# A change to a kernel

A Trainium2 kernel in Tile for eight cores. Each change is traced through the code before it is run; then its result is given, and at the end why.

## The inputs

From the reference program:

~~~python
kernel_name = 'mk_macaron_d1_jaxref_r8_fdc081'
_drawn_inputs = setup_float32
def setup_float32(seed: int=0):
    np.random.seed(seed)
    _w = jnp.asarray
    def _L0_attn_setup():
        import jax, jax.numpy as jnp
        import numpy as np
        EMBED_DIM = 128
        NUM_HEADS = 16
        HEAD_DIM = EMBED_DIM // NUM_HEADS
        MASKED = True
        key = jax.random.key(0)
        ks = jax.random.split(key, 9)
        B, S, E = (4, 256, EMBED_DIM)
        sc = 1.0 / np.sqrt(E)
        return {'x': jax.random.normal(ks[0], (B, S, E), jnp.float32), 'wq': jax.random.normal(ks[1], (E, E), jnp.float32) * sc, 'bq': jax.random.normal(ks[2], (E,), jnp.float32) * 0.02, 'wk': jax.random.normal(ks[3], (E, E), jnp.float32) * sc, 'bk': jax.random.normal(ks[4], (E,), jnp.float32) * 0.02, 'wv': jax.random.normal(ks[5], (E, E), jnp.float32) * sc, 'bv': jax.random.normal(ks[6], (E,), jnp.float32) * 0.02, 'wo': jax.random.normal(ks[7], (E, E), jnp.float32) * sc, 'bo': jax.random.normal(ks[8], (E,), jnp.float32) * 0.02}
    _L0_attn_in = _L0_attn_setup()
    def _L0_ffn_setup():
        import jax, jax.numpy as jnp
        import numpy as np
        N_EXP = 8
        TOP_K = 2
        CAPACITY_FACTOR = 1.25
        key = jax.random.key(0)
        ks = jax.random.split(key, 5)
        B, T, D = (4, 128, 128)
        H = 4 * D
        E = N_EXP
        x = jax.random.normal(ks[0], (B, T, D), jnp.float32)
        gate_w = jax.random.normal(ks[1], (D, E), jnp.float32) * 0.02
        c_fc = jax.random.normal(ks[2], (E, D, H), jnp.float32) * 0.02
        fc_bias = jnp.zeros((E, 1, H), jnp.float32)
        c_proj = jax.random.normal(ks[3], (E, H, D), jnp.float32) * 0.02
        proj_bias = jnp.zeros((E, 1, D), jnp.float32)
        return dict(x=x, gate_w=gate_w, c_fc=c_fc, fc_bias=fc_bias, c_proj=c_proj, proj_bias=proj_bias)
    _L0_ffn_in = _L0_ffn_setup()
    _d = {'L0_attn_x': _L0_attn_in['x'], 'L0_attn_wq': _L0_attn_in['wq'], 'L0_attn_bq': _L0_attn_in['bq'], 'L0_attn_wk': _L0_attn_in['wk'], 'L0_attn_bk': _L0_attn_in['bk'], 'L0_attn_wv': _L0_attn_in['wv'], 'L0_attn_bv': _L0_attn_in['bv'], 'L0_attn_wo': _L0_attn_in['wo'], 'L0_attn_bo': _L0_attn_in['bo'], 'L0_ffn_gate_w': _L0_ffn_in['gate_w'], 'L0_ffn_c_fc': _L0_ffn_in['c_fc'], 'L0_ffn_fc_bias': _L0_ffn_in['fc_bias'], 'L0_ffn_c_proj': _L0_ffn_in['c_proj'], 'L0_ffn_proj_bias': _L0_ffn_in['proj_bias']}
    _x0 = _d['L0_attn_x']
    _d['L0_attn_x'] = jax.random.normal(jax.random.fold_in(jax.random.key(0), 1), (4, 1024, 128), dtype=_x0.dtype)
    del _x0
    return _d
def setup_float32(seed=0):
    import zlib
    import numpy as np
    out = dict(_drawn_inputs(seed))
    spreads = {'L0_ffn_fc_bias': (0.0, 0.452), 'L0_ffn_proj_bias': (0.0, 0.1)}
    factors = {'L0_attn_bq': 8.0, 'L0_attn_bk': 8.0, 'L0_attn_bo': 2.694}
    for name, (base, spread) in spreads.items():
        noise = np.random.default_rng([zlib.crc32(name.encode()), seed]).standard_normal(out[name].shape)
        drawn = base * np.exp(spread * noise) if base else spread * noise
        out[name] = jnp.asarray(drawn.astype(out[name].dtype))
    for name, factor in factors.items():
        out[name] = (out[name] * factor).astype(out[name].dtype)
    return out
def setup_inputs():
    return {k: jnp.asarray(v).astype(jnp.bfloat16) for k, v in setup_float32(0).items()}
~~~

## The kernel

This version passes the check below.

~~~python
import numpy as np
import ml_dtypes
import concourse.bass as bass
import concourse.tile as tile
from concourse import mybir
from concourse.kernels.custom_comms.operand import DstId, remote_transfer
from concourse.kernels.custom_comms.subchip_allgather import plan
from concourse.libnrt import PhysicalAddress, get_dma_mask_from_physical
BF = mybir.dt.bfloat16
F32 = mybir.dt.float32
AF = mybir.ActivationFunctionType
ALU = mybir.AluOpType
AX = mybir.AxisListType
CHIP = [list(range(8))]
CAP = 1280.0
EPS = 1e-5
SCALE = float(1.0 / np.sqrt(8.0))
LIM = 40.0 * 40.0 * 8.0
def input_shard_spec():
    return {"L0_attn_x": (("core_a", "core_b"), None, None)}
def _consts():
    bf = ml_dtypes.bfloat16
    i = np.arange(128)
    c = np.arange(64)
    per = np.zeros((8, 128, 64 + 128 + 8), np.float32)
    big = float(ml_dtypes.finfo(bf).max)
    for r in range(8):
        p, b = r % 2, r // 2
        m = np.zeros((128, 64), np.float32)
        m[:64] = c[:64, None] <= c[None, :]
        m[64:] = c[:64, None] <= c[None, :] - 1 + p
        per[r, :, 0:64] = m * big
        per[r, :, 64:192] = i[:, None] < i[None, :] + p
        per[r, :, 192:200] = (np.arange(8) // 2 < b)[None, :]
    sh = np.zeros((128, 128 * 3 + 4 + 16), np.float32)
    sh[:, 0:128] = np.eye(128)
    sh[:, 128:256] = np.eye(128)
    sh[127, 128:256] -= 1.0
    sh[:, 256:384] = i[:, None] < i[None, :]
    sh[:, 384:388] = i[:, None] // 8 % 4 == np.arange(4)[None, :]
    sh[:, 388:404] = i[:, None] // 8 == np.arange(16)[None, :]
    return per.astype(bf), sh.astype(bf)
def kernel(tc, ins, outs):
    from contextlib import ExitStack
    with ExitStack() as st:
        _kernel(tc, ins, outs[0], st)
def _kernel(tc, ins, out, st):
    from contextlib import ExitStack
    nc = tc.nc
    v, s, t, g = nc.vector, nc.scalar, nc.tensor, nc.gpsimd
    P = 128
    HALF = ((0, 1), (2, 3))
    per_np, sh_np = _consts()
    per_d = nc.inline_tensor(per_np, name="percore")
    sh_d = nc.inline_tensor(sh_np, name="shconst")
    pid = nc.sync.partition_id()
    vpid = v.partition_id()
    cp = st.enter_context(tc.sbuf_pool(name="cp", bufs=1))
    GA = cp.tile([P, 8, 64], BF, name="GA")
    GB = [cp.tile([P, 8, 32], BF, name=f"GB{h}") for h in (0, 1)]
    ko = [cp.tile([P, 2, 256], BF, name=f"ko{h}") for h in (0, 1)]
    every = [cp.tile([P, 2, 8, 128], BF, name=f"every{h}") for h in (0, 1)]
    cc = st.enter_context(
        tc.collective(replica_groups=CHIP, shared_outs=[x[:] for x in (GA, *GB, *ko, *every)], sems=9))
    wk = st.enter_context(tc.sbuf_pool(name="wk", bufs=2))
    ps = st.enter_context(tc.psum_pool(name="ps", bufs=1))
    st.enter_context(tc.manual_schedule())
    turn = {"big": 0, "bank": 0, "esp": 0}
    def big(nm, n=2):
        k = turn["big"] % n
        turn["big"] = k + 1
        return ps.tile([P, 2, 512], F32, name=nm, tag=f"d{k}", offset=4096 * k)
    def single(nm, k, shape=(P, 512), dt=F32):
        return ps.tile(list(shape), dt, name=nm, tag=f"b{k}", offset=2048 * k)
    def bank(nm, k=None):
        if k is None:
            k = 4 + turn["bank"]
            turn["bank"] ^= 1
        return single(nm, k, (P, 2, 2, 128))
    def small(nm, shape=(P, 512), dt=F32, tag="small"):
        return single(nm, {"cx": 6, "small": 7}[tag], shape, dt)
    xf = [cp.tile([P, 2, 2, 128], BF, name=f"xf{h}") for h in (0, 1)]
    def load_x(h):
        nc.sync.dma_start(
            out=xf[h][:], in_=ins["L0_attn_x"][0, 512 * h : 512 * h + 512].rearrange("(j i q) d -> i j q d", j=2, i=128, q=2))
    load_x(0)
    sh = cp.tile([P, 404], BF, name="sh")
    W1r = [cp.tile([P, 2, 512], BF, name=f"w1r{k}") for k in range(4)]
    W1 = cp.tile([P, 8, 512], BF, name="w1")
    W2 = [cp.tile([P, 2, 4, 128], BF, name=f"w2_{k}") for k in range(4)]
    gw = cp.tile([P, 8], BF, name="gw")
    per = cp.tile([P, 200], BF, name="per")
    b2 = cp.tile([P, 128], BF, name="b2")
    bcol = cp.tile([P, 3], BF, name="bcol")
    bo2 = cp.tile([P, 128], BF, name="bo2")
    borow = cp.tile([1, 128], BF, name="borow")
    wraw = cp.tile([P, 4, 128], BF, name="wraw")
    def load_w1(q, k):
        q.dma_start(out=W1r[k][:], in_=ins["L0_ffn_c_fc"][2 * k : 2 * k + 2].rearrange("e d h -> d e h"))
    rb = cp.tile([P, 6, 512], BF, name="rb")
    def load_row(q, k):
        q.dma_start(
            out=rb[:, 2 * k - 2 : 2 * k, :],
            in_=ins["L0_ffn_c_fc"][2 * k : 2 * k + 2, 127:128, :].rearrange("e o h -> o e h").to_broadcast([P, 2, 512]))
    s.dma_start(out=sh[:], in_=sh_d[:, :])
    load_w1(nc.sync, 0)
    s.dma_start(out=W1[127:128, :, :], in_=ins["L0_ffn_fc_bias"][:, :, :].rearrange("e o h -> o e h"))
    load_x(1)
    s.dma_start(out=gw[:], in_=ins["L0_ffn_gate_w"][:, :])
    load_w1(nc.sync, 1)
    load_row(nc.sync, 1)
    load_w1(nc.sync, 2)
    load_row(nc.sync, 2)
    def load_w2(k):
        nc.sync.dma_start(
            out=W2[k][:], in_=ins["L0_ffn_c_proj"][2 * k : 2 * k + 2].rearrange("e (p c) d -> p e c d", c=4))
    load_w2(0)
    load_w1(nc.sync, 3)
    load_row(nc.sync, 3)
    nc.sync.dma_start(out=per[:], in_=per_d[bass.ds(pid, 1), :, :].rearrange("o p f -> (o p) f"))
    load_w2(1)
    ident, drop, tri, hmask = sh[:, 0:128], sh[:, 128:256], sh[:, 256:384], sh[:, 384:388]
    hsum = sh[:, 388:404]
    cmask, ptri, earl = per[:, 0:64], per[:, 64:192], per[:, 192:200]
    warm = cp.tile([P, 2], F32, name="warm")
    g.memset(warm[:], 0.0)
    mhalf = cp.tile([P, 2], F32, name="mhalf")
    g.memset(mhalf[:], -0.5)
    iota8 = cp.tile([P, 8], F32, name="iota8")
    g.iota(iota8[:], pattern=[[1, 8]], base=0, channel_multiplier=0, allow_small_or_imprecise_dtypes=True)
    s.activation(out=warm[:, 1:2], in_=warm[:, 0:1], func=AF.Gelu)
    gwf = cp.tile([P, 8], BF, name="gwf")
    zeros = cp.tile([P, 512], BF, name="zeros")
    v.memset(zeros[:], 0.0)
    def keep_warm(n, bk=7):
        held["idle"] = idle = single("idle", bk)
        for k in range(n):
            t.matmul(idle[:], lhsT=zeros[:, 0:128], rhs=zeros[:], start=True, stop=True)
    held = {}
    keep_warm(7, 5)
    fxT = [cp.tile([P, 256], BF, name=f"fxT{h}") for h in (0, 1)]
    for h in (0, 1):
        v.memset(fxT[h][:], 1.0)
    ones = cp.tile([P, 128], BF, name="ones")
    v.memset(ones[:], 1.0)
    wb = cp.tile([P, 4, 128], BF, name="wb")
    g.memset(wb[:], 0.0)
    g.memset(b2[:], 0.0)
    g.memset(bo2[:], 0.0)
    vA = [cp.tile([P, 4, 16, 9], BF, name=f"vA{h}") for h in (0, 1)]
    esp = [cp.tile([P, 4, 256], BF, name=f"esp{k}") for k in range(4)]
    esq = [cp.tile([P, 8, 128], BF, name=f"esq{k}") for k in (0, 1)]
    for h in (0, 1):
        v.memset(vA[h][:, :, :, 8:9], 1.0)
    for x in esp + esq:
        v.memset(x[:, :, 0:64], 0.0)
    class Norm:
        def __init__(self, src, dst, js, tag):
            self.src, self.dst, self.js, self.tag = src, dst, js, tag
        def stats(self):
            self.sums()
            self.scale()
        def sums(self):
            n = len(self.js)
            self.stt = wk.tile([P, n, 6], F32, name="bst", tag="bst" + self.tag)
            for k, j in enumerate(self.js):
                v.bn_stats(out=self.stt[:, k, :], in_=self.src(j))
        def scale(self):
            n = len(self.js)
            self.mv = wk.tile([P, n, 2], F32, name="mv", tag="mv" + self.tag)
            self.rs = wk.tile([P, n], F32, name="rs", tag="rs" + self.tag)
            for k, j in enumerate(self.js):
                v.bn_aggr(out=self.mv[:, k, :], in_=self.stt[:, k, :])
            ve = wk.tile([P, n], F32, name="ve", tag="ve" + self.tag)
            v.tensor_scalar(out=ve[:], in0=self.mv[:, :, 1], scalar1=EPS, scalar2=None, op0=ALU.add)
            g.tensor_tensor(out=self.rs[:], in0=ve[:], in1=mhalf[:, 0:n], op=ALU.pow)
        def apply(self):
            for k, j in enumerate(self.js):
                v.tensor_scalar(
                    out=self.dst[:, j, :], in0=self.src(j), scalar1=self.mv[:, k, 0:1], scalar2=self.rs[:, k : k + 1],
                    op0=ALU.subtract, op1=ALU.mult,
                )
    def transpose2(src, js, tag="small"):
        pt = small("pt", (P, 256), BF, tag)
        for k, j in enumerate(js):
            t.transpose(pt[:, 128 * k : 128 * (k + 1)], src[:, j, :], ident)
        return pt
    HALF = ((0, 1), (2, 3))
    class Ffn:
        def __init__(self, nm, src, pieces):
            self.nm, self.src, self.pieces = nm, src, pieces
            self.xn = cp.tile([P, 4, 128], BF, name=nm + "xn", tag="ffnxn")
            self.ln = [Norm(src, self.xn, HALF[h], "f") for h in (0, 1)]
            self.oh = [cp.tile([P, len(js), 16], BF, name=f"{nm}oh{k}") for k, (_, _, js) in enumerate(pieces)]
            self.base = [cp.tile([P, 24], BF, name=f"{nm}base{k}") for k in range(len(pieces))]
            self.peer = [cp.tile([P, len(js), 16], BF, name=f"{nm}peer{k}") for k, (_, _, js) in enumerate(pieces)]
            self.ohw = cp.tile([P, 4, 16], F32, name=nm + "ohw", tag="ffnohw")
            self.W = cp.tile([P, 4, 8], F32, name=nm + "W", tag="ffnW")
            self.WT = cp.tile([P, 512], BF, name=nm + "WT", tag="ffnWT")
            self.hT = [[None] * 8, [None] * 8]
            self.lg = {}
            self.op = {}
            self.inited = set()
            self.z = cp.tile([P, 8, 2, 128], BF, name=nm + "z", tag="ffnz")
            self.late = 8
            self.dg = cp.tile([P, 2, 8, 128], BF, name=nm + "dg", tag="ffndg")
        def tr(self, h, tag="small"):
            self.pt = getattr(self, "pt", {})
            self.pt[h] = transpose2(self.xn, HALF[h], tag)
        def evac(self, h):
            v.tensor_copy(out=fxT[h][0:127, :], in_=self.pt[h][0:127, :])
        def gate(self, k, js):
            n = len(self.pieces[k][2])
            if k not in self.lg:
                self.lg[k] = small("lg", (P, n, 8))
            for j in js:
                t.matmul(
                    self.lg[k][:, j - self.pieces[k][2][0], :], lhsT=fxT[j // 2][:, 128 * (j % 2) : 128 * (j % 2) + 128],
                    rhs=gwf[:], start=True, stop=True)
        def route(self, k):
            G, sem, js = self.pieces[k]
            n = len(js)
            ls = wk.tile([P, n, 8], F32, name="ls", tag=f"ls{n}")
            v.tensor_copy(out=ls[:], in_=self.lg[k][:])
            mx = wk.tile([P, n, 8], F32, name="mx", tag=f"mx{n}")
            ix = wk.tile([P, n, 8], mybir.dt.uint32, name="ix", tag=f"ix{n}")
            for a in range(n):
                v.max(out=mx[:, a, :], in_=ls[:, a, :])
            for a in range(n):
                v.max_index(out=ix[:, a, :], in_max=mx[:, a, :], in_values=ls[:, a, :])
            ixf = wk.tile([P, 2 * n], F32, name="ixf", tag=f"ixf{n}")
            v.tensor_copy(out=ixf[:].rearrange("p (a b) -> p a b", b=2), in_=ix[:, :, 0:2])
            ohv = self.oh[k][:].rearrange("p j (k e) -> p (j k) e", k=2)
            v.tensor_tensor(
                out=ohv, in0=iota8[:, None, :].to_broadcast([P, 2 * n, 8]),
                in1=ixf[:, :, None].to_broadcast([P, 2 * n, 8]), op=ALU.is_equal,
            )
            self.inc = cc.remote_dma_broadcast_einops(
                G[:], self.oh[k][:].rearrange("p j f -> p (j f)"), remote_sem=sem, repeat="R p f -> S p R f")
            d = wk.tile([P, n], F32, name="d", tag=f"d{n}")
            v.tensor_tensor(out=d[:], in0=mx[:, :, 0], in1=mx[:, :, 1], op=ALU.subtract)
            self.d = d
        def probs(self, k):
            n = len(self.pieces[k][2])
            j0 = self.pieces[k][2][0]
            th = wk.tile([P, n], F32, name="th", tag=f"th{n}")
            s.activation(out=th[:], in_=self.d[:], func=AF.Tanh, scale=0.5)
            pw = wk.tile([P, n, 2], F32, name="pw", tag=f"pw{n}")
            g.tensor_scalar(out=pw[:, :, 0], in0=th[:], scalar1=0.25, scalar2=0.25, op0=ALU.mult, op1=ALU.add)
            g.tensor_scalar(out=pw[:, :, 1], in0=th[:], scalar1=-0.25, scalar2=0.25, op0=ALU.mult, op1=ALU.add)
            g.tensor_tensor(
                out=self.ohw[:, j0 : j0 + n, :].rearrange("p j (k e) -> p (j k) e", k=2),
                in0=self.oh[k][:].rearrange("p j (k e) -> p (j k) e", k=2),
                in1=pw[:].rearrange("p j k -> p (j k)")[:, :, None].to_broadcast([P, 2 * n, 8]), op=ALU.mult)
        def counts(self, k):
            G, sem, js = self.pieces[k]
            n = len(js)
            cc.wait_inc(sem, self.inc, acquire=[G[:]])
            gs = wk.tile([P, 8, 16], BF, name="gs", tag="gs")
            gm = wk.tile([P, 8, 16], BF, name="gm", tag="gm")
            v.tensor_copy(
                out=self.peer[k][:].rearrange("p j f -> p (j f)"),
                in_=G[:].rearrange("p (b q) f -> p b q f", q=2)[:, bass.ds(vpid // 2, 1), bass.ds(1 - vpid % 2, 1), :].rearrange("p b q f -> p (b q f)"))
            with nc.allow_low_precision("counts up to 32 are exact in bf16"):
                v.tensor_reduce(out=gs[:], in_=G[:].rearrange("p r (j f) -> p r f j", j=n), axis=AX.X, op=ALU.add)
                v.tensor_tensor(out=gm[:], in0=gs[:], in1=earl[:, :, None].to_broadcast([P, 8, 16]), op=ALU.mult)
                v.tensor_reduce(out=self.base[k][:, 16:24], in_=gs[:, :, 0:8].rearrange("p r f -> p f r"), axis=AX.X, op=ALU.add)
                v.tensor_reduce(out=self.base[k][:, 0:16], in_=gm[:].rearrange("p r f -> p f r"), axis=AX.X, op=ALU.add)
        def ranks(self):
            rk = small("rk", (P, 4, 16))
            t.matmul(rk[:, :, :], lhsT=ones[:], rhs=zeros[:, 0:64].rearrange("p (j f) -> p j f", j=4), start=True, stop=False)
            for k, (G, sem, js) in enumerate(self.pieces):
                n, j0 = len(js), js[0]
                for src, tr in ((self.oh[k], tri), (self.peer[k], ptri)):
                    t.matmul(rk[:, j0 : j0 + n, :], lhsT=tr, rhs=src[:], start=False, stop=False)
                    for a, j in enumerate(js):
                        if j < 3:
                            t.matmul(
                                rk[:, j + 1 : 4, :], lhsT=ones[:], rhs=src[:, a : a + 1, :].to_broadcast([P, 3 - j, 16]),
                                start=False, stop=False)
            for k in range(len(self.pieces)):
                t.matmul(rk[:, :, 8:16], lhsT=ones[:], rhs=self.base[k][:, None, 16:24].to_broadcast([P, 4, 8]), start=False, stop=False)
                t.matmul(
                    rk[:, :, :], lhsT=ones[:], rhs=self.base[k][:, None, 0:16].to_broadcast([P, 4, 16]), start=False,
                    stop=k == len(self.pieces) - 1)
            kw = wk.tile([P, 4, 16], F32, name="kw", tag="kw")
            v.scalar_tensor_tensor(out=kw[:], in0=rk[:], scalar=CAP, in1=self.ohw[:], op0=ALU.is_lt, op1=ALU.mult)
            v.tensor_tensor(out=self.W[:], in0=kw[:, :, 0:8], in1=kw[:, :, 8:16], op=ALU.add)
            g.tensor_copy(out=wb[:, :, 0:8], in_=self.W[:])
        def bias(self):
            wt = small("wt", (P, 512), BF, "cx")
            for j in range(4):
                t.transpose(wt[:, 128 * j : 128 * j + 128], wb[:, j, :], ident)
            v.tensor_copy(out=self.WT[:], in_=wt[:])
        def bias_init(self, h, acc):
            self.inited.add(h)
            bp = small("bp", (P, 2, 128), F32, "cx")
            for k, j in enumerate(HALF[h]):
                t.matmul(bp[:, k, :], lhsT=self.WT[:, 128 * j : 128 * j + 128], rhs=b2[:], start=True, stop=True)
            for k, j in enumerate(HALF[h]):
                v.tensor_tensor(out=acc[:, j, :], in0=bp[:, k, :], in1=self.src(j), op=ALU.add)
        def up(self, h, e):
            hp = big("hp")
            hv = hp[:].rearrange("p a b -> p (a b)")
            for c in range(4):
                t.matmul(
                    hv[:, 256 * c : 256 * c + 256], lhsT=W1[:, e, :].rearrange("d (p c) -> d c p", c=4)[:, c, :],
                    rhs=fxT[h][:], start=True, stop=True,
                )
            hT = cp.tile([P, 4, 256], BF, name="hT", tag=f"hT{h}", bufs=8)
            s.activation(out=hT[:].rearrange("p c n -> p (c n)"), in_=hv, func=AF.Gelu)
            self.hT[h][e] = hT
        def down(self, h, e, bk=None):
            if e % 2 == 0 or bk is not None:
                self.bank = bank("op", bk)
            op, hT = self.bank[:, e % 2], self.hT[h][e]
            for k in (0, 1):
                for c in range(4):
                    t.matmul(
                        op[:, k, :], lhsT=hT[:, c, 128 * k : 128 * k + 128], rhs=W2[e // 2][:, e % 2, c, :],
                        start=c == 0, stop=c == 3)
            self.op[h, e] = op
        def add(self, h, e, acc, dst=None):
            op = self.op.pop((h, e))
            for k in (0, 1):
                j = HALF[h][k]
                v.scalar_tensor_tensor(
                    out=(acc if dst is None else dst)[:, j, :], in0=op[:, k, :], scalar=self.W[:, j, e : e + 1],
                    in1=acc[:, j, :], op0=ALU.mult, op1=ALU.add,
                )
        def adds(self, h, e, acc, dst=None):
            self.add(h, e, acc)
            self.add(h, e + 1, acc, dst)
        def downs(self, h, e, k=None):
            self.down(h, e, k)
            self.down(h, e + 1)
        def stash(self, e):
            v.tensor_copy(out=self.z[:, e : e + 2, :, :], in_=self.bank[:])
        def diag(self):
            m = self.late
            for eng, k, e0, n in ((g, 1, m - 4, 4), (v, 0, 0, m), (v, 1, 0, m - 4)):
                if n == 0:
                    continue
                eng.tensor_tensor(
                    out=self.dg[:, k, e0 : e0 + n, :], in0=ident[:, None, :].to_broadcast([P, n, 128]),
                    in1=self.W[:, k, e0 : e0 + n, None].to_broadcast([P, n, 128]), op=ALU.mult)
        def total(self, acc):
            tp = small("tot", (P, 2, 128))
            for k in (0, 1):
                t.matmul(tp[:, k, :], lhsT=self.WT[:, 128 * k : 128 * k + 128], rhs=b2[:], start=True, stop=False)
                for e in range(self.late):
                    t.matmul(
                        tp[:, k, :], lhsT=self.dg[:, k, e, :], rhs=self.z[:, e, k, :], start=False, stop=e == self.late - 1)
            for k in (0, 1):
                v.tensor_tensor(out=acc[:, k, :], in0=tp[:, k, :], in1=self.src(k), op=ALU.add)
    acc1 = cp.tile([P, 4, 128], F32, name="acc1")
    acc2 = cp.tile([P, 4, 128], F32, name="acc2")
    acc3 = cp.tile([P, 4, 128], F32, name="acc3")
    fin = cp.tile([P, 4, 128], BF, name="fin")
    f1 = Ffn("f1", lambda j: xf[j // 2][:, j % 2, bass.ds(vpid % 2, 1), :].rearrange("p q d -> p (q d)"), [(GA, cc.sems[0], (0, 1, 2, 3))])
    wps = {}
    def w1mm(e):
        wps[e] = bank("wp", {0: 4, 1: 2, 2: 4, 3: 3}.get(e))[:].rearrange("p a k d -> p (a k d)")
        t.matmul(wps[e], lhsT=drop, rhs=W1r[e // 2][:, e % 2, :], start=True, stop=True)
    def w1evac(e, eng):
        if eng is s:
            s.activation(out=W1[0:127, e, :], in_=wps[e][0:127, :], func=AF.Copy)
        else:
            v.tensor_copy(out=W1[0:127, e, :], in_=wps[e][0:127, :])
    def w1sub(e):
        v.tensor_tensor(out=W1[0:127, e, :], in0=W1r[e // 2][0:127, e % 2, :], in1=rb[0:127, e - 2, :], op=ALU.subtract)
    f1.late = 4
    v.memset(gwf[:], 0.0)
    f1.ln[0].stats()
    f1.ln[1].sums()
    for e in (0, 1):
        w1mm(e)
        w1evac(e, s)
    gp = small("gp", (P, 8), tag="cx")
    t.matmul(gp[:], lhsT=drop, rhs=gw[:], start=True, stop=True)
    f1.ln[0].apply()
    f1.ln[1].scale()
    f1.tr(0)
    f1.evac(0)
    v.tensor_copy(out=gwf[0:127, :], in_=gp[0:127, :])
    v.tensor_copy(out=warm[:, 0:1], in_=held["idle"][:, 0:1])
    w1sub(2)
    w1sub(3)
    f1.ln[1].apply()
    f1.up(0, 0)
    f1.up(0, 1)
    f1.tr(1, "cx")
    f1.evac(1)
    f1.gate(0, (0, 1, 2, 3))
    w1sub(4)
    f1.route(0)
    v.memset(W2[2][0:1, 0, 0, 0:1], 0.0)
    load_w2(2)
    load_w2(3)
    for k, nm in enumerate(("wq", "wk", "wv", "wo")):
        nc.sync.dma_start(out=wraw[:, k, :], in_=ins["L0_attn_" + nm][:, :])
    nc.sync.dma_start(out=b2[0:8, :], in_=ins["L0_ffn_proj_bias"][:, :, :].rearrange("e o d -> (e o) d"))
    for k, nm in enumerate(("bq", "bk", "bv")):
        nc.sync.dma_start(out=bcol[:, k : k + 1], in_=ins["L0_attn_" + nm][:].rearrange("(p o) -> p o", o=1))
    nc.sync.dma_start(out=borow[:], in_=ins["L0_attn_bo"][:].rearrange("(o d) -> o d", o=1))
    f1.up(0, 2)
    w1sub(5)
    f1.probs(0)
    f1.down(0, 0)
    f1.up(0, 3)
    w1sub(6)
    w1sub(7)
    f1.down(0, 1)
    f1.stash(0)
    f1.up(0, 4)
    f1.down(0, 2)
    f1.up(0, 5)
    f1.counts(0)
    f1.down(0, 3)
    f1.up(0, 6)
    f1.ranks()
    f1.stash(2)
    f1.down(0, 4)
    f1.up(0, 7)
    f1.diag()
    f1.bias()
    f1.down(0, 5)
    f1.up(1, 0)
    f1.total(acc1)
    f1.adds(0, 4, acc1)
    f1.down(0, 6)
    f1.up(1, 1)
    f1.down(0, 7)
    f1.adds(0, 6, acc1)
    f1.up(1, 2)
    hm = cp.tile([P, 4, 64], BF, name="hm")
    g.tensor_copy(out=hm[:], in_=hmask[:, :, None].to_broadcast([P, 4, 64]))
    WT = cp.tile([P, 4, 128], BF, name="WT")
    pw_ = small("pw", (P, 512), BF)
    for k in range(4):
        t.transpose(pw_[:, 128 * k : 128 * k + 128], wraw[:, k, :], ident)
    v.tensor_copy(out=WT[:].rearrange("p k d -> p (k d)"), in_=pw_[:])
    xn2 = cp.tile([P, 4, 128], BF, name="xn2")
    kT = [cp.tile([P, 4, 2, 64], BF, name=f"kT{h}") for h in (0, 1)]
    qs = [cp.tile([P, 256], BF, name=f"qs{h}") for h in (0, 1)]
    qm = [cp.tile([P, 4, 256], BF, name=f"qm{h}") for h in (0, 1)]
    kx = [cp.tile([P, 4, 2, 64], BF, name=f"kx{h}") for h in (0, 1)]
    ln2 = [Norm(lambda j: acc1[:, j, :], xn2, HALF[h], "a") for h in (0, 1)]
    def a_tr(h):
        held["pt"] = transpose2(xn2, HALF[h], ("cx", "small")[h])
    def a_own(h):
        v.tensor_copy(out=ko[h][:, 0, :], in_=held["pt"][:])
        for arm in tc.SwitchCoreId([mybir.EngineType.Pool], n=128):
            me = plan(2, 0)[arm.pa.phys]
            (w,) = [w for w in me.writes if w.dst != me.phys]
            pa = PhysicalAddress.from_phys(w.dst)
            mask = get_dma_mask_from_physical(me.phys, w.dst)
            cc.remote_dma(
                ko[h][:, 1, :], ko[h][:, 0, :], remote_sem=cc.sems[3 + h], pid=pa.pnc, routing_id=pa.rid, dma_engine_mask=mask)
        g.tensor_copy(out=kx[h][:, :, 0, :], in_=ko[h][:, 0, :].rearrange("p (t c) -> p t c", t=4))
    def k_evac(h, q, src, eng):
        dst = kT[h][:, :, q, :]
        src = src.rearrange("p (t c) -> p t c", t=4)
        if eng is s:
            s.activation(out=dst, in_=src, func=AF.Identity, bias=bk32[:])
        else:
            v.tensor_scalar(out=dst, in0=src, scalar1=bcol[:, 1:2], scalar2=None, op0=ALU.add)
    def a_q(h, eng):
        qk = small("qk", (P, 2, 256))
        t.matmul(qk[:, 0, :], lhsT=WT[:, 0, :], rhs=ko[h][:, 0, :], start=True, stop=True)
        t.matmul(qk[:, 1, :], lhsT=WT[:, 1, :], rhs=ko[h][:, 0, :], start=True, stop=True)
        v.tensor_scalar(out=qs[h][:], in0=qk[:, 0, :], scalar1=bcol[:, 0:1], scalar2=None, op0=ALU.add)
        k_evac(h, 0, qk[:, 1, :], eng)
    def a_qm(h):
        for c in (0, 2):
            v.tensor_tensor(
                out=qm[h][:, c : c + 2, :].rearrange("p m (t c) -> p m t c", t=4),
                in0=qs[h][:, None, :].to_broadcast([P, 2, 256]).rearrange("p m (t c) -> p m t c", t=4),
                in1=hm[:, c : c + 2, None, :].to_broadcast([P, 2, 4, 64]), op=ALU.mult)
    def a_peer(h, eng):
        cc.wait_inc(cc.sems[3 + h], 16, acquire=[ko[h][:, 1, :]])
        kp = single("kp", 5, (P, 256))
        t.matmul(kp[:], lhsT=WT[:, 1, :], rhs=ko[h][:, 1, :], start=True, stop=True)
        v.tensor_copy(out=kx[h][:, :, 1, :], in_=ko[h][:, 1, :].rearrange("p (t c) -> p t c", t=4))
        k_evac(h, 1, kp[:], eng)
    def b_q():
        qk = small("qk", (P, 256))
        t.matmul(qk[:], lhsT=WT[:, 0, :], rhs=ko[1][:, 0, :], start=True, stop=True)
        v.tensor_scalar(out=qs[1][:], in0=qk[:], scalar1=bcol[:, 0:1], scalar2=None, op0=ALU.add)
    def b_k():
        cc.wait_inc(cc.sems[4], 16, acquire=[ko[1][:, 1, :]])
        kp = small("kp", (P, 2, 256))
        t.matmul(kp[:].rearrange("p q c -> p (q c)"), lhsT=WT[:, 1, :], rhs=ko[1][:].rearrange("p q c -> p (q c)"), start=True, stop=True)
        v.tensor_copy(out=kx[1][:, :, 1, :], in_=ko[1][:, 1, :].rearrange("p (t c) -> p t c", t=4))
        v.tensor_scalar(
            out=kT[1][:].rearrange("p t q c -> p q t c"), in0=kp[:].rearrange("p q (t c) -> p q t c", t=4),
            scalar1=bcol[:, 1:2], scalar2=None, op0=ALU.add)
    def a_v(h):
        vp = small("vp", (P, 4, 128))
        for b in range(4):
            t.matmul(vp[:, b, :], lhsT=kx[h][:, b, :, :].rearrange("p q c -> p (q c)"), rhs=WT[:, 2, :], start=True, stop=True)
        v.tensor_copy(
            out=vA[h][:, :, :, 0:8].rearrange("p b h d -> p (b h) d"), in_=vp[:].rearrange("p b (h d) -> p (b h) d", h=16))
    def groups(h):
        out = []
        for tb in range(4 * h + 4):
            c0 = max(0, 64 * (tb - 4 * h))
            nx = 2 if c0 < 128 else 4
            out += [(tb, c0, x, nx) for x in range(0, 4, nx)]
        return out
    LAG = 3
    def attend(bg, idle):
        gr = [(h, *x) for h in (0, 1) for x in groups(h)]
        evs = []
        turn["big"] = 0
        last = len(gr) - 1
        due = {p: [p - LAG] for p in range(LAG, last)}
        due[LAG], due[LAG + 1], due[LAG + 2], due[LAG + 3] = [], [0, 1], [], [2, 3]
        due[last] = [last - 3, last - 2]
        due[last + 1], due[last + 2] = [last - 1], [last]
        for p in range(len(gr) + 2):
            if p <= last:
                h, tb, c0, x0, nx = gr[p]
                n = 256 - c0
                sps = [big("sp", 3) for _ in (0, 1)]
                for _ in range(idle.get(p, 2)):
                    t.matmul(sps[0][:, 0, :], lhsT=zeros[:, 0:128], rhs=zeros[:], start=True, stop=True)
                for r in range(4):
                    rows = slice(32 * r, 32 * r + 32)
                    t.matmul(
                        sps[r // 2][:, r % 2, 0 : nx * n].rearrange("p (x c) -> p x c", x=nx),
                        lhsT=kT[tb // 4][rows, tb % 4, :, :].rearrange("p q c -> p (q c)"),
                        rhs=qm[h][rows, x0 : x0 + nx, c0:256], start=True, stop=True)
                for a in (0, 1):
                    if n == 192:
                        ev, pad = esp[turn["esp"] % 4][:], 64
                        turn["esp"] += 1
                    elif n == 64:
                        ev, pad = esq[a][:], 64
                    else:
                        es = wk.tile([P, 1024], BF, name="es", tag="es", bufs=8)
                        ev, pad = es[:].rearrange("p (h c) -> p h c", c=n), 0
                    s.activation(
                        out=ev[:, :, pad : pad + n].rearrange("p (a x) c -> p a x c", a=2),
                        in_=sps[a][:, :, 0 : nx * n].rearrange("p a (x c) -> p a x c", x=nx), func=AF.Exp, scale=SCALE)
                    evs.append((ev, pad))
            todo = bg.get(p, [])
            own = [o for o in due.get(p, ()) if o not in todo]
            for o in own:
                mask(*gr[o], evs[2 * o : 2 * o + 2])
            for f in [*todo, *own]:
                if callable(f):
                    f()
                else:
                    if f not in own:
                        mask(*gr[f], evs[2 * f : 2 * f + 2])
                    weigh(*gr[f], evs[2 * f : 2 * f + 2])
    def mask(h, tb, c0, x0, nx, evs):
        if tb // 4 == h:
            for ev, pad in evs:
                v.tensor_tensor(
                    out=ev[:, :, pad : pad + 64], in0=ev[:, :, pad : pad + 64],
                    in1=cmask[:, None, :].to_broadcast([P, 2 * nx, 64]), op=ALU.min)
    def weigh(h, tb, c0, x0, nx, evs):
        if tb == 0 and x0 == 0:
            cx = small("cx", (P, 2, 16, 9), tag="cx")
            held["cx"] = cx
            t.matmul(cx[:].rearrange("p a h d -> p (a h d)"), lhsT=ones[:], rhs=zeros[:, 0:288], start=True, stop=False)
        cx = held["cx"]
        for a in (0, 1):
            ev, pad = evs[a]
            for k in range(2 * nx):
                hd = 4 * (2 * a + k // nx) + x0 + k % nx
                for qt in range(c0 // 128, 2):
                    lo = 128 * qt - c0 + pad
                    t.matmul(
                        cx[:, qt, hd, :], lhsT=ev[:, k, lo : lo + 128], rhs=vA[tb // 4][:, tb % 4, hd, :],
                        start=False, stop=False)
        if tb == 4 * h + 3:
            t.matmul(
                cx[:].rearrange("p a h d -> p (a h d)"), lhsT=ones[:], rhs=zeros[:, 0:288], start=False, stop=True)
            p_norm(h)
    def normed(cx, cn):
        cv = cx[:].rearrange("p a h d -> p (a h) d")
        ri = wk.tile([P, 32], F32, name="ri", tag="ri")
        v.reciprocal(out=ri[:], in_=cv[:, :, 8])
        v.tensor_tensor(
            out=cn[:].rearrange("p a (h d) -> p (a h) d", h=16), in0=cv[:, :, 0:8], in1=ri[:, :, None].to_broadcast([P, 32, 8]), op=ALU.mult)
    def p_norm(h):
        held["cn"] = wk.tile([P, 2, 128], BF, name="cn", tag="cn")
        normed(held["cx"], held["cn"])
    n2 = cp.tile([16, 2, 2], F32, name="n2")
    okh = [cp.tile([16, 1], BF, name=f"okh{h}") for h in (0, 1)]
    flag = cp.tile([1, 2], mybir.dt.int32, name="flag")
    unsafe = {}
    sq = [cp.tile([P, 3, 256], BF, name=f"sq{h}") for h in (0, 1)]
    def b_sqq(h):
        g.tensor_tensor(out=sq[h][:, 0, :], in0=qs[h][:], in1=qs[h][:], op=ALU.mult)
    def b_sqk(h):
        kv = kT[h][:].rearrange("p t q c -> p (t q c)")
        g.tensor_tensor(out=sq[h][:, 1:3, :].rearrange("p a c -> p (a c)"), in0=kv, in1=kv, op=ALU.mult)
    def b_norm(h, a):
        pn = small("pn", (16, 512 if a else 256))
        t.matmul(pn[:], lhsT=hsum, rhs=sq[h][:, a : 2 * a + 1, :].rearrange("p a c -> p (a c)"), start=True, stop=True)
        v.tensor_reduce(out=n2[:, h, a : a + 1], in_=pn[:], axis=AX.X, op=ALU.max)
    def b_ok(h):
        kn = n2[:, 0, 1:2]
        if h == 1:
            kn = wk.tile([16, 1], F32, name="kn", tag="kn")[:]
            g.tensor_tensor(out=kn, in0=n2[:, 0, 1:2], in1=n2[:, 1, 1:2], op=ALU.add)
        pr = wk.tile([16, 1], F32, name="pr", tag="pr")
        g.tensor_tensor(out=pr[:], in0=n2[:, h, 0:1], in1=kn, op=ALU.mult)
        g.tensor_scalar(out=okh[h][:], in0=pr[:], scalar1=LIM, scalar2=None, op0=ALU.is_le)
    def b_flag(h):
        pf = small("pf", (1, 1))
        t.matmul(pf[:], lhsT=ones[0:16, 0:1], rhs=okh[h][:], start=True, stop=True)
        v.tensor_scalar(out=flag[0:1, h : h + 1], in0=pf[:], scalar1=15.5, scalar2=None, op0=ALU.is_lt)
    def b_load(h):
        unsafe[h] = nc.values_load(flag[0:1, h : h + 1], min_val=0, max_val=1)
    def exact(h, table):
        cn = held["cn"]
        with tc.If(unsafe[h] != 0):
            lm = wk.tile([P, 2, 128], BF, name="lm", tag="lm", bufs=1)
            v.memset(lm[:], 0.0)
            v.memset(lm[:, 1, 0:64], -1e30)
            for b in (0, 1):
                v.tensor_scalar(
                    out=lm[:, b, 64 * b : 64 * b + 64], in0=cmask, scalar1=1.0, scalar2=-1e30, op0=ALU.is_lt, op1=ALU.mult)
            ctx = wk.tile([P, 2, 16, 9], F32, name="fctx", tag="fctx", bufs=1)
            with tc.For_i(0, 16, 1) as hd:
                qh = wk.tile([P, 256], BF, name="fqh", tag="fqh", bufs=1)
                vh = wk.tile([P, 8, 9], BF, name="fvh", tag="fvh", bufs=1)
                cl = wk.tile([P, 1], F32, name="fcl", tag="fcl", bufs=1)
                v.tensor_copy(out=cl[:], in_=hsum[:, bass.ds(hd, 1)])
                v.tensor_scalar(out=qh[:], in0=qs[h][:], scalar1=cl[:], scalar2=None, op0=ALU.mult)
                for k in range(h + 1):
                    v.tensor_copy(
                        out=vh[:, 4 * k : 4 * k + 4, :], in_=vA[k][:, :, bass.ds(hd, 1), :].rearrange("p b o d -> p b (o d)"))
                for qt in (0, 1):
                    nb = 4 * h + 2 * qt + 2
                    sv = big("fsp", 1)[:].rearrange("p a b -> p (a b)")
                    for kb in range(0, nb, 4):
                        m = min(4, nb - kb)
                        t.matmul(
                            sv[:, 128 * kb : 128 * (kb + m)], lhsT=qh[:, 128 * qt : 128 * qt + 128],
                            rhs=kT[kb // 4][:, 0:m, :, :].rearrange("p t q c -> p (t q c)"), start=True, stop=kb + 4 < nb)
                    for b in (0, 1):
                        kb = nb - 2 + b
                        t.matmul(sv[:, 128 * kb : 128 * kb + 128], lhsT=lm[:, b, :], rhs=ident, start=False, stop=b == 1)
                    mx = wk.tile([P, 2], F32, name="fmx", tag="fmx")
                    v.tensor_reduce(out=mx[:, 0:1], in_=sv[:, 0 : 128 * nb], axis=AX.X, op=ALU.max)
                    v.tensor_scalar(out=mx[:, 1:2], in0=mx[:, 0:1], scalar1=-SCALE, scalar2=None, op0=ALU.mult)
                    pe = wk.tile([P, 1024], BF, name="fpe", tag="fpe", bufs=1)
                    s.activation(out=pe[:, 0 : 128 * nb], in_=sv[:, 0 : 128 * nb], func=AF.Exp, scale=SCALE, bias=mx[:, 1:2])
                    pt = single("fpt", 4, (P, 1024), BF)
                    for kb in range(nb):
                        t.transpose(pt[:, 128 * kb : 128 * kb + 128], pe[:, 128 * kb : 128 * kb + 128], ident)
                    pT = wk.tile([P, 1024], BF, name="fpT", tag="fpT", bufs=1)
                    v.tensor_copy(out=pT[:, 0 : 128 * nb], in_=pt[:, 0 : 128 * nb])
                    cx = small("fcx", (P, 9))
                    for kb in range(nb):
                        t.matmul(cx[:], lhsT=pT[:, 128 * kb : 128 * kb + 128], rhs=vh[:, kb, :], start=kb == 0, stop=kb == nb - 1)
                    v.tensor_copy(out=ctx[:, qt, bass.ds(hd, 1), :].rearrange("p o d -> p (o d)"), in_=cx[:])
            normed(ctx, cn)
            if table is not None:
                s.activation(out=warm[:, 1:2], in_=warm[:, 0:1], func=table)
    def p_tr(h):
        pt = transpose2(held["cn"], (0, 1))
        cT = wk.tile([P, 256], BF, name="cT", tag="cT")
        v.tensor_copy(out=cT[:], in_=pt[:])
        held["cT"] = cT
    def p_out(h):
        xp = small("xp", (P, 2, 128))
        for k in (0, 1):
            t.matmul(xp[:, k, :], lhsT=held["cT"][:, 128 * k : 128 * k + 128], rhs=WT[:, 3, :], start=True, stop=False)
            t.matmul(xp[:, k, :], lhsT=ones[:], rhs=bo2[:], start=False, stop=True)
        v.tensor_tensor(out=acc2[:, 2 * h : 2 * h + 2, :], in0=xp[:], in1=acc1[:, 2 * h : 2 * h + 2, :], op=ALU.add)
    bk32 = cp.tile([P, 1], F32, name="bk32")
    g.tensor_copy(out=bk32[:], in_=bcol[:, 1:2])
    ln2[0].stats()
    f1.up(1, 3)
    f1.bias_init(1, acc1)
    f1.up(1, 4)
    f1.down(1, 0, 4)
    ln2[0].apply()
    f1.up(1, 5)
    f1.down(1, 1)
    f1.up(1, 6)
    a_tr(0)
    a_own(0)
    f1.add(1, 0, acc1)
    f1.up(1, 7)
    a_q(0, s)
    a_qm(0)
    f1.downs(1, 2, 6)
    a_peer(0, v)
    s.activation(out=warm[:, 1:2], in_=warm[:, 0:1], func=AF.Exp)
    f1.add(1, 1, acc1)
    f2 = Ffn("f2", lambda j: acc2[:, j, :], [(GB[h], cc.sems[1 + h], HALF[h]) for h in (0, 1)])
    def obias():
        pb = small("pbo", (P, 128))
        t.matmul(pb[0:1, :], lhsT=bcol[:, 2:3], rhs=WT[:, 3, :], start=True, stop=True)
        v.tensor_tensor(out=bo2[0:1, :], in0=pb[0:1, :], in1=borow[:], op=ALU.add)
    attend({
        0: [lambda: f1.downs(1, 4, 7), lambda: f1.adds(1, 2, acc1)],
        1: [lambda: f1.downs(1, 6, 6), lambda: f1.adds(1, 4, acc1),
            lambda: f1.adds(1, 6, acc1), lambda: ln2[1].stats()],
        2: [lambda: a_v(0)],
        3: [lambda: keep_warm(4, 6), lambda: b_sqq(0), lambda: b_sqk(0), lambda: ln2[1].apply()],
        4: [lambda: a_tr(1), lambda: a_own(1), lambda: keep_warm(2), 0, b_q, lambda: a_qm(1)],
        5: [lambda: keep_warm(3), lambda: b_sqq(1)],
        6: [lambda: b_norm(0, 0)],
        7: [lambda: b_norm(0, 1), lambda: b_ok(0)],
        8: [lambda: b_flag(0), b_k, lambda: b_sqk(1)],
        9: [lambda: a_v(1), lambda: b_load(0)],
        10: [lambda: exact(0, None), lambda: p_tr(0), obias],
        11: [lambda: p_out(0), lambda: f2.ln[0].stats()],
        12: [lambda: f2.ln[0].apply()],
        13: [lambda: f2.tr(0), lambda: f2.evac(0)],
        14: [lambda: f2.gate(0, HALF[0]), lambda: f2.route(0), lambda: b_norm(1, 0)],
        15: [lambda: f2.probs(0), lambda: b_norm(1, 1), lambda: b_ok(1)],
        17: [lambda: b_flag(1)],
        18: [lambda: f2.counts(0), lambda: b_load(1)],
        20: [lambda: turn.update(big=1), lambda: f2.up(0, 0)],
    }, {0: 0, 1: 0, 2: 0, 3: 0, 4: 0, 5: 0, 6: 0})
    f2.up(0, 1)
    exact(1, AF.Gelu)
    p_tr(1)
    f2.up(0, 2)
    p_out(1)
    f2.ln[1].stats()
    f2.down(0, 0)
    f2.up(0, 3)
    f2.down(0, 1)
    f2.stash(0)
    f2.up(0, 4)
    f2.down(0, 2)
    f2.up(0, 5)
    f2.ln[1].apply()
    f2.tr(1)
    f2.evac(1)
    f2.down(0, 3)
    f2.gate(1, HALF[1])
    f2.route(1)
    f2.stash(2)
    f2.up(0, 6)
    f2.probs(1)
    f2.down(0, 4)
    f2.up(0, 7)
    f2.down(0, 5)
    f2.counts(1)
    f2.stash(4)
    f2.up(1, 0)
    f2.down(0, 6)
    f2.up(1, 1)
    f2.down(0, 7)
    f2.up(1, 2)
    f2.stash(6)
    f2.ranks()
    f2.down(1, 0)
    f2.up(1, 3)
    f2.diag()
    f2.bias()
    f2.down(1, 1)
    f2.up(1, 4)
    f2.down(1, 2)
    f2.bias_init(1, acc3)
    f2.adds(1, 0, acc3)
    f2.up(1, 5)
    f2.total(fin)
    f2.down(1, 3)
    ov = out.rearrange("b (j i q) d -> j i b (q d)", j=4, i=128, q=2)
    def store(h):
        inc = []
        for k, j in enumerate(HALF[h]):
            inc.append(cc.remote_dma_broadcast_einops(
                every[h][:, k, :, :], fin[:, j, :], remote_sem=cc.sems[5 + j], repeat="R p d -> S p R d"))
        for k, j in enumerate(HALF[h]):
            cc.wait_inc(cc.sems[5 + j], inc[k], acquire=[every[h][:, k, :, :]])
            nc.sync.dma_start(out=ov[j], in_=every[h][:, k, :, :].rearrange("p (b q) d -> p b (q d)", q=2))
    store(0)
    f2.adds(1, 2, acc3)
    f2.up(1, 6)
    f2.down(1, 4, 4)
    f2.add(1, 4, acc3)
    f2.up(1, 7)
    for e in (5, 6, 7):
        f2.down(1, e, e)
        f2.add(1, e, acc3, fin if e == 7 else None)
    store(1)
~~~

## The check

Each version is built for the chip and then run in the instruction-level simulator with its race detector on. The run must end, and the outputs must be finite and agree with the reference within bounds. A version can fail by a data race, a semaphore race, a deadlock, NaN or inf, wrong values, a read of memory that it has not written, or a refusal by the build. The simulator fills memory that was never written with NaN and refuses most reads of bytes that still belong to an earlier tile. Tile gives a tile its slot at its first write; tiles of one tag take their slots in the order in which the code first writes them, while other ready work may be reordered; a deadlock over slots is found when the kernel is built.

## Change 1, to the kernel above

~~~diff
--- before.py
+++ after.py
@@ -203,6 +203,7 @@
             self.inited = set()
             self.z = cp.tile([P, 8, 2, 128], BF, name=nm + "z", tag="ffnz")
             self.late = 8
+            self.pr = {}
             self.dg = cp.tile([P, 2, 8, 128], BF, name=nm + "dg", tag="ffndg")
         def tr(self, h, tag="small"):
             self.pt = getattr(self, "pt", {})
@@ -310,6 +311,19 @@
             hT = cp.tile([P, 4, 256], BF, name="hT", tag=f"hT{h}", bufs=8)
             s.activation(out=hT[:].rearrange("p c n -> p (c n)"), in_=hv, func=AF.Gelu)
             self.hT[h][e] = hT
+        def pre(self, e, k):
+            if k == 0:
+                self.pr[e] = cp.tile([P, 4, 256], BF, name="pre", tag="pre", bufs=5)
+            pp = small("pp", (P, 2, 256))
+            for c in (0, 1):
+                t.matmul(
+                    pp[:, c, :], lhsT=W1[:, e, :].rearrange("d (p c) -> d c p", c=4)[:, 2 * k + c, :], rhs=fxT[0][:],
+                    start=True, stop=True)
+            v.tensor_copy(out=self.pr[e][:, 2 * k : 2 * k + 2, :], in_=pp[:])
+        def act(self, e):
+            hT = cp.tile([P, 4, 256], BF, name="hT", tag="hT0", bufs=8)
+            s.activation(out=hT[:], in_=self.pr.pop(e)[:], func=AF.Gelu)
+            self.hT[0][e] = hT
         def down(self, h, e, bk=None):
             if e % 2 == 0 or bk is not None:
                 self.bank = bank("op", bk)
@@ -546,13 +560,14 @@
                     evs.append((ev, pad))
             todo = bg.get(p, [])
             own = [o for o in due.get(p, ()) if o not in todo]
-            for o in own:
+            early = own if p < 7 else due.get(p, ())
+            for o in early:
                 mask(*gr[o], evs[2 * o : 2 * o + 2])
             for f in [*todo, *own]:
                 if callable(f):
                     f()
                 else:
-                    if f not in own:
+                    if f not in early:
                         mask(*gr[f], evs[2 * f : 2 * f + 2])
                     weigh(*gr[f], evs[2 * f : 2 * f + 2])
     def mask(h, tb, c0, x0, nx, evs):
@@ -714,48 +729,50 @@
         8: [lambda: b_flag(0), b_k, lambda: b_sqk(1)],
         9: [lambda: a_v(1), lambda: b_load(0)],
         10: [lambda: exact(0, None), lambda: p_tr(0), obias],
-        11: [lambda: p_out(0), lambda: f2.ln[0].stats()],
-        12: [lambda: f2.ln[0].apply()],
+        11: [lambda: p_out(0), lambda: f2.ln[0].stats(), lambda: b_norm(1, 0)],
+        12: [lambda: f2.ln[0].apply(), lambda: b_norm(1, 1), lambda: b_ok(1)],
         13: [lambda: f2.tr(0), lambda: f2.evac(0)],
-        14: [lambda: f2.gate(0, HALF[0]), lambda: f2.route(0), lambda: b_norm(1, 0)],
-        15: [lambda: f2.probs(0), lambda: b_norm(1, 1), lambda: b_ok(1)],
-        17: [lambda: b_flag(1)],
-        18: [lambda: f2.counts(0), lambda: b_load(1)],
-        20: [lambda: turn.update(big=1), lambda: f2.up(0, 0)],
-    }, {0: 0, 1: 0, 2: 0, 3: 0, 4: 0, 5: 0, 6: 0})
-    f2.up(0, 1)
+        14: [lambda: f2.gate(0, HALF[0]), lambda: f2.route(0), 11, lambda: f2.pre(0, 0)],
+        15: [lambda: f2.pre(0, 1), 12, lambda: f2.pre(1, 0), lambda: f2.probs(0)],
+        16: [lambda: f2.pre(1, 1), 13, lambda: f2.pre(2, 0)],
+        17: [lambda: f2.pre(2, 1), 14, lambda: b_flag(1)],
+        18: [lambda: f2.pre(3, 0), 15, lambda: f2.pre(3, 1)],
+        19: [lambda: f2.pre(4, 0), 16, lambda: b_load(1), lambda: f2.counts(0), lambda: f2.pre(4, 1)],
+        20: [lambda: turn.update(big=1), lambda: f2.up(0, 5)],
+    }, {0: 0, 1: 0, 2: 0, 3: 0, 4: 0, 5: 0, 6: 0, 15: 0, 16: 0, 17: 0, 18: 0, 19: 0})
+    f2.act(0)
     exact(1, AF.Gelu)
     p_tr(1)
-    f2.up(0, 2)
+    f2.act(1)
     p_out(1)
     f2.ln[1].stats()
+    f2.up(0, 6)
+    f2.act(4)
+    f2.up(0, 7)
     f2.down(0, 0)
-    f2.up(0, 3)
     f2.down(0, 1)
     f2.stash(0)
-    f2.up(0, 4)
-    f2.down(0, 2)
-    f2.up(0, 5)
     f2.ln[1].apply()
+    f2.act(2)
     f2.tr(1)
     f2.evac(1)
-    f2.down(0, 3)
     f2.gate(1, HALF[1])
     f2.route(1)
-    f2.stash(2)
-    f2.up(0, 6)
+    f2.act(3)
     f2.probs(1)
     f2.down(0, 4)
-    f2.up(0, 7)
     f2.down(0, 5)
+    f2.up(1, 0)
+    f2.stash(4)
+    f2.down(0, 6)
+    f2.down(0, 7)
+    f2.up(1, 1)
     f2.counts(1)
-    f2.stash(4)
-    f2.up(1, 0)
-    f2.down(0, 6)
-    f2.up(1, 1)
-    f2.down(0, 7)
+    f2.stash(6)
+    f2.down(0, 2)
     f2.up(1, 2)
-    f2.stash(6)
+    f2.down(0, 3)
+    f2.stash(2)
     f2.ranks()
     f2.down(1, 0)
     f2.up(1, 3)
~~~

### Trace

1. The diff, in order.
 - `Ffn.__init__`: adds the dict `self.pr`.
 - New `pre(e, k)`: tag `pre` in `cp` (5 bufs, bf16 [P,4,256]), PSUM bank 7 through `small`, reads `W1` and `fxT[0]`. New `act(e)`: tag `hT0`, Gelu from SBUF.
 - `attend`: `early` replaces `own` in deciding where masks go.
 - Schedule: `b_norm(1,*)` and `b_ok(1)` move to steps 11 and 12; the weighings 11 to 16 enter `bg`; `pre` is spread over steps 14 to 19; `b_load(1)` and `counts(0)` move to step 19; `up(0,5)` replaces `up(0,0)` at step 20. The idle matmuls go at steps 15 to 19.
 - Tail: `act` replaces `up(0,0..4)`; downs, stashes and `counts(1)` are reordered.

2. `pre` layout. For k=0 the chunks are `2 * k + c` = 0,1; for k=1 they are 2,3. They go to `self.pr[e][:, 2 * k : 2 * k + 2, :]`, so chunk c lands at index c, as in `up`, where `hv[:, 256 * c ...]` becomes `hT[:, c, :]`. `pp` is 2x256 fp32 = 2048 B, one bank. The second `start=True` clears written-bits of the bank but not data (the Trainium skill's PSUM page), and each product is a single matmul with nothing accumulated after it. Does clearing touch the open `cx` accumulation? No: `cx` is in bank 6, `pp` in bank 7. The copy out is VectorE reading fp32 PSUM and writing bf16 SBUF, which is legal; the Gelu in `act` is SBUF to SBUF on ScalarE.

3. Who writes what `pre` reads? `fxT[0]` gets rows 0..126 from `f2.evac(0)` at step 13 and row 127 from the early memset of 1.0. The first `pre(0,0)` is at step 14. `W1` was filled during `f1`, including its bias row 127. No later line rewrites `fxT[0]`. Rounding the pre-activation to bf16 adds about 2^-9 relative error, the same size as the rounding of `hT`, so it does not threaten the values.

4. Coverage of `pr`. Step 14 does (0,0); 15 does (0,1),(1,0); 16 does (1,1),(2,0); 17 does (2,1); 18 does (3,0),(3,1); 19 does (4,0),(4,1). So experts 0..4 are complete, with k=0 before k=1 each time. Five tiles in five buffers need no reuse. `act` pops 0,1,4,2,3, each once; `up` supplies 5,6,7. All eight `hT[0]` entries exist.

5. `hT0` slots. `f1` took eight; `f2` takes eight in the order 5,0,1,6,4,7,2,3. The slots reused belong to `f1` tiles whose last readers, `f1.down(0, 0..7)`, ran before `attend`. No ninth `f2` tile is needed, so no slot cycle arises.

6. Bank 7, one buffer: does any tile remain in use after its successor is written?
 - Step 11: `xp` is read by its add inside `p_out`, then `pn`. Step 12: `pn` only. Step 13: `pt` is read by `evac(0)`.
 - Step 14: `lg` is written by `gate`, read by the `ls` copy in `route(0)`, then `pp`.
 - Step 17: `pp` is copied out before `b_flag(1)` writes `pf`, which `b_flag` itself reads.
 - Tail: `pt` in `tr(1)`, `evac(1)`, `lg`, `route(1)`; no other bank-7 tile intervenes.
 Every lifetime ends before the next first write.

7. Weighing order. `groups(0)` gives 2+2+1+1 = 6 and `groups(1)` gives 8+2+2+1+1 = 14, so `gr` has 20 entries and `last` is 19. `due[14]` = [11], up to `due[18]` = [15]; `due[19]` = [16,17], `due[20]` = [18], `due[21]` = [19]. At step 14, 11 is in `todo`, `own` is empty and `early` = [11]. At step 19, `todo` holds 16, `own` = [17], `early` = [16,17]: 16 is weighed in the middle and 17 at the end. No group is lost, doubled or masked twice, since the later test is `if f not in early`. At step 4, `early` is `own` = [1], and 0 is masked in the loop as before. At steps 7 to 13 `todo` holds no integers, so nothing changes. The accumulation still opens at group 6 and closes at 19.

8. `es` has 8 buffers. At step 15 groups 12, 13, 14 hold six and group 15 takes two; the slots come from group 11, weighed at step 14 before any step-15 write. The weighings moved within their step, so the count of live tiles stays 8.

9. Idle matmuls removed. Do they fill bytes read later? At step 15 (tb4, c0=0) the scores cover 512 columns; at 16 and 17 (tb5) 2x192 = 384; at 18 4x128 = 512; at 19 4x64 = 256. Exp reads only `0 : nx * n`, exactly what the score matmuls write with `start=True`. `sps[0]` is still first written before `sps[1]`.

10. The safety flag. `b_norm(1,0)` at step 11 needs `sq[1][:,0]`, from `b_sqq(1)` at step 5. `b_norm(1,1)` at 12 needs `b_sqk(1)` at 8, after `b_k` fills both halves of `kT[1]`. `b_ok(1)` follows both norms, `b_flag(1)` is at 17, `b_load(1)` at 19, and `exact(1)` after `attend`. Each precedes its reader.

11. Exchange. `route(0)` sets `self.inc` at step 14; `counts(0)` uses it at 19, before `route(1)` overwrites it. `self.d` from `route(0)` is used by `probs(0)` at 15. `counts(1)` comes after `route(1)`, on another semaphore. Could delaying a wait form a cross-core cycle? Each core sends before it waits on that same exchange, and no send was put behind a new wait on a later exchange. It closes.

12. PSUM pairs d0..d2. Step 18 uses d0,d1; step 19 uses d2,d0. `turn.update(big=1)` puts `up(0,5)` on d1, free after step 18's exps. `exact(1)` builds `big("fsp", 1)` on d0 and leaves `turn` at 1, so `up(0,6)` takes d1, after the Gelu of `up(0,5)`, and `up(0,7)` takes d0. Its bank-7 tile follows finished `pp` copies. Gelu mixing with Exp costs table switches only; inside its `tc.If`, `exact(1, AF.Gelu)` restores Gelu's set.

13. Banks 4/5 and stashes. New order of pairs: (0,1), (4,5), (6,7), (2,3). `stash(0)` precedes `down(0,4)`; `stash(4)` precedes `down(0,6)`; `stash(6)` precedes `down(0,2)`; `stash(2)` follows `down(0,3)`. So `self.bank` is the right pair each time. The pair (6,7) reuses the bank of (0,1), already copied; (2,3) reuses that of (4,5); `down(1,0)` that of (6,7). Four toggles as before, so later parity is equal. `total` finds all eight `z` experts written.

14. Readiness of the other operands: `act(2)` and `act(3)` precede `down(0,2)`; `act(4)` and `up(0,5)` precede `down(0,4)`; `evac(1)` precedes `up(1,0)`; `counts(1)` precedes `ranks`, which reads `base[1]` and `peer[1]`. Names `pre`, `act`, `pr` collide with no other attribute.

15. Space. `pre` adds 5x2048 = 10240 B per partition. Large items in `cp` (hT 32768, three weight sets of 8192, esp and esq 12288, every 8192, and the rest) come to about 132 KB, `wk` to about 29 KB. With the addition, near 170 KB, far under the roughly 208 KiB usable.

16. Weighing: no fault was found. The riskiest new access is `pp` in the one-buffer bank 7 between `lg`, `pf` and the next `pp`; it is closed by `v.tensor_copy(out=self.pr[e][:, 2 * k : 2 * k + 2, :], in_=pp[:])` ending each lifetime inside `pre`. The forecast is a pass.

Verdict before the run: it passes the check (chance of passing: 90 in 100).

### Result

The version passed the check.

## Why change 1 passed

A near version read memory that it had not written, or went out of bounds:

~~~text
concourse.bass_interp.WorkerFailure: Worker process crashed during simulation: 1 (exit code 1), 2 (exit code 1), 4 (exit code 1), 6 (exit code 1), 7 (exit code 1), 8 (exit code 1)
Worker 1 raised RuntimeError: Attempt to read data for psum tensor op_2040 (id: 135) accessed memory that's potentially conflicting with
- op_1983 (line 74, id: 131)
(The other workers' errors are in this exception's `raised`, and on stderr.)
~~~

From that version to this one:

~~~diff
--- before.py
+++ after.py
@@ -769,6 +769,6 @@
     f2.up(1, 1)
     f2.counts(1)
+    f2.stash(6)
     f2.down(0, 2)
-    f2.stash(6)
     f2.up(1, 2)
     f2.down(0, 3)
~~~

The fragile place is the reordered tail. `stash(e)` takes no tile as argument: it copies whatever `self.bank` names, and `down` replaces that name whenever `e % 2 == 0`. The printed code thus sets the rule for `stash`: a pair that it copies must be copied out after its odd `down` and before the next `down` that replaces the name.

This version issues `f2.down(0, 7)`, `f2.stash(6)`, then `f2.down(0, 2)`, and `f2.stash(2)` only after `f2.down(0, 3)`. In the passing kernel the same rule held because `f2.stash(6)` stood after `f2.down(0, 7)` and before `f2.down(1, 0)`.

The near version differs only in that `f2.down(0, 2)` comes before `f2.stash(6)`. The name then meant the new tile, of which only the expert 2 half was written. The copy also took the expert 3 half, whose bytes still belonged to the bank's earlier tile. The message says this of `op_2040` and `op_1983`; likely these are the pairs (2,3) and (4,5), which share a bank by the two-bank toggle. Had the read been allowed, experts 6 and 7 would never have reached `z` (not run).

`pre` holds because its own copy empties bank 7 before the next tile there.

On a chip. No chip run of this version is shown, and a pass in the simulator leaves that open.

The trace in hindsight. The forecast was right. Step 13 decided it: it listed each stash against the neighbouring `down` and closed with "`self.bank` is the right pair each time", including that `stash(6)` precedes `down(0,2)`, the very order the near version breaks. Recounted: 20 groups, the eight `hT0` tiles in order 5,0,1,6,4,7,2,3, the `d0`..`d2` turns, five `pre` tiles of 2048 B, and the space total of about 132 KB in `cp` all agree with the code. The pass settles, for the simulator, the delayed `counts(0)`, the bank 7 reuse and the bf16 rounding of the pre-activations. Step 16 named bank 7 as the riskiest place; the near failure lay in bank 5, which the toggle gives to both (4,5) and (2,3).

To carry over. When calls are reordered around a helper that reads a "current tile" attribute, such as `stash` reading `self.bank`, list every call that rebinds the attribute and check that each copy falls after its pair's last write and before the next rebinding.
